# A change to a kernel

A Trainium2 kernel in raw Bass. Each change is traced through the code before it is run; then its result is given, and at the end why.

## The inputs

From the reference program:

~~~python
kernel_name = 'mk_flamingo_gated_d2_seqx_r2_3e72f8'
~~~

The reference program's inputs, by name, type and shape:

~~~text
x: float32 [2, 2048, 512]
ctx_1024: float32 [2, 154, 512]
mask_BxSxS2_ik0: int32 [2, 2048, 154]
g_xattn: float32 [2]
g_ffn: float32 [2]
L0_xattn_wq_w: float32 [512, 512]
L0_xattn_wk_w: float32 [512, 512]
L0_xattn_wv_w: float32 [512, 512]
L0_xattn_dense_w: float32 [512, 512]
L0_xattn_wq_b: float32 [512]
L0_xattn_wk_b: float32 [512]
L0_xattn_wv_b: float32 [512]
L0_xattn_dense_b: float32 [512]
L0_ffn_W1: float32 [512, 2048]
L0_ffn_b1: float32 [2048]
L0_ffn_W2: float32 [2048, 512]
L0_ffn_b2: float32 [512]
L1_xattn_Wq: float32 [512, 512]
L1_xattn_bq: float32 [512]
L1_xattn_Wk: float32 [512, 512]
L1_xattn_bk: float32 [512]
L1_xattn_Wv: float32 [512, 512]
L1_xattn_bv: float32 [512]
L1_xattn_qn_scale: float32 [512]
L1_xattn_qn_bias: float32 [512]
L1_xattn_kn_scale: float32 [512]
L1_xattn_kn_bias: float32 [512]
L1_xattn_vn_scale: float32 [512]
L1_xattn_vn_bias: float32 [512]
L1_xattn_Wo: float32 [512, 512]
L1_xattn_bo: float32 [512]
L1_ffn_w1: float32 [512, 2048]
L1_ffn_b1: float32 [2048]
L1_ffn_w2: float32 [2048, 512]
L1_ffn_b2: float32 [512]
~~~

## The kernel

This version passes the check below. Parts that the changes do not touch are left out, as marked.

~~~python
import concourse.bass as bass
from concourse import mybir
from concourse.alu_op_type import AluOpType as ALU
from contextlib import ExitStack
from dataclasses import dataclass
import numpy as np
DT = mybir.dt
F32, F32R, BF16, F16, I32 = DT.float32, DT.float32r, DT.bfloat16, DT.float16, DT.int32
ACT = mybir.ActivationFunctionType
AX = mybir.AxisListType
B, S, D = 2, 2048, 512
KEYS, HEADS, DH = 154, 16, 32
INNER = 2048
P = 128
KT = D // P
MT = INNER // P
GH = P // DH
CHUNK = 512
QT = CHUNK // P
# ... lines 20 to 26 left out
ROUND_256 = float(1.5 * 2 ** 15)
ROUND_4 = float(1.5 * 2 ** 21)
HALF_STEP = 0.125
ROUND_IN = ROUND_256 + HALF_STEP
# ... lines 31 to 39 left out
class Keys:
    hi: object
    lo: object
# ... lines 43 to 47 left out
class Named:
# ... lines 49 to 54 left out
    def sb(self, name, shape, dt=F32):
        return self.ctx.enter_context(self.nc.sbuf_tensor(f"{self.prefix}_{name}", shape, dt))
    def ps(self, name, shape, dt=F32):
        return self.ctx.enter_context(self.nc.psum_tensor(f"{self.prefix}_{name}", shape, dt))
    def sem(self, name):
        self.sems.append(self.nc.alloc_semaphore(f"{self.prefix}_{name}"))
        return self.sems[-1]
def constants_phase(nc, ident, ident_bf, gates, ident_dram, gates_dram):
    with ExitStack() as ctx:
        n = Named(nc, ctx, "const")
        loaded, cast = n.sem("loaded"), n.sem("cast")
        block = ctx.enter_context(nc.Block())
# ... lines 67 to 71 left out
        def _(act):
            act.wait_ge(loaded, 32)
            nc.scalar.activation(gates[:, :], gates[:, :], ACT.Tanh).then_inc(cast, 1)
            nc.scalar.activation(ident_bf[:, :], ident[:, :], ACT.Copy).then_inc(cast, 1)
def context_phase(nc, pre, w, ident, norm, wq, wd, keys):
    with ExitStack() as ctx:
        n = Named(nc, ctx, pre + "ctx")
        names = ("ctx", "wk", "wv", "wq", "wd")
        stage = [n.sb(f"stage_{x}", [P, 4 * D]) for x in names]
        ctx_s = [n.sb(f"ctx_{x}", [P, 4 * D], F32R) for x in ("hi", "lo")]
        wk_s = [n.sb(f"wk_{x}", [P, 4 * D], F32R) for x in ("hi", "lo")]
        wv_s = [n.sb(f"wv_{x}", [P, 4 * D], F32R) for x in ("hi", "lo")]
        split = [ctx_s, wk_s, wv_s, wq, wd]
        ctx_v = [x[:, :].rearrange("p (b k c) -> p b k c", b=B, k=KT) for x in ctx_s]
        nat = n.sb("nat", [P, 8, D])
        k_all = n.sb("k_all", [P, B, KT, KPAD])
        row_bias = n.sb("row_bias", [P, 2, D])
        col = n.sb("col", [P, 2, KT])
        v_norm = n.sb("v_norm", [P, 2, D])
# ... lines 91 to 94 left out
        ps = n.ps("ps", [P, 8, D])
# ... lines 96 to 107 left out
        block = ctx.enter_context(nc.Block())
        rows = [slice(DH * j, DH * (j + 1)) for j in range(GH)]
        @block.sync
        def _(sp):
            for st, src, sem in zip(stage, (w["ctxT"], w["wk"], w["wv"], w["wq"], w["wd"]), loaded):
# ... lines 113 to 128 left out
        def _(act):
            for i, (st, (hi, _)) in enumerate(zip(stage, split)):
                act.wait_ge(loaded[i], 32 if i == 0 else 16)
                nc.scalar.activation(hi[:, :], st[:, :], ACT.Copy).then_inc(hi_done, 1)
            if norm:
                act.wait_ge(small_loaded, small)
            for b in range(B):
                for t in range(KT):
# ... lines 137 to 142 left out
                    else:
                        nc.scalar.activation(k_all[:, b, t, :], src, ACT.Copy).then_inc(k_shifted, 1)
            act.wait_ge(zeroed, 4)
            for b in range(B):
                act.wait_ge(k_scaled, b + 1)
                nc.scalar.activation(keys.hi[:, b, :, :], k_all[:, b, :, :], ACT.Copy).then_inc(k_hi, 1)
                act.wait_ge(k_hi, b + 1)
                for j in range(GH):
                    nc.scalar.activation(keys.bd[rows[j], b, :, j, :], k_all[rows[j], b, :, 0:KEYS],
                                         ACT.Copy).then_inc(bd_done, 1)
                    nc.scalar.activation(keys.tail_hi[rows[j], b, :, j, :],
                                         k_all[rows[j], b, :, P:KPAD], ACT.Copy).then_inc(bd_done, 1)
        @block.gpsimd
        def _(pool):
# ... lines 157 to 160 left out
            if norm:
                nc.gpsimd.memset(minus_half[:, :], -0.5).then_inc(half_set, 1)
                pool.wait_ge(half_set, 1)
                for u in range(8):
                    pool.wait_ge(mv_done, u + 1)
                    nc.gpsimd.tensor_scalar(rstd[:, u:u + 1], mv[:, u, 1:2], HEAD_LN_EPS, None,
                                            ALU.add).then_inc(eps_added, 1)
# ... lines 168 to 171 left out
        def _(dve):
            for i, (st, (hi, lo)) in enumerate(zip(stage, split)):
                dve.wait_ge(hi_done, i + 1)
                nc.vector.tensor_tensor(lo[:, :], st[:, :], hi[:, :].bitcast(F32),
                                        ALU.subtract).then_inc(lo_done, 1)
            dve.wait_ge(small_loaded, small)
            for u in range(8):
                dve.wait_ge(proj_done, u + 1)
                nc.vector.tensor_tensor(nat[:, u, :], ps[:, u, :], row_bias[:, u // 4, :],
                                        ALU.add).then_inc(bias_added, 1)
# ... lines 182 to 186 left out
            if norm:
# ... lines 188 to 192 left out
                for i in range(4):
# ... lines 194 to 197 left out
                    nc.vector.tensor_tensor(nat[:, 4 + i, :], nat[:, 4 + i, :], v_norm[:, 1, :],
                                            ALU.add).then_inc(v_ready, 1)
# ... lines 200 to 214 left out
            for b in range(B):
                dve.wait_ge(k_hi, b + 1)
                nc.vector.tensor_tensor(keys.lo[:, b, :, :], k_all[:, b, :, :],
                                        keys.hi[:, b, :, :].bitcast(F32), ALU.subtract).then_inc(k_lo, 1)
# ... lines 219 to 225 left out
        def _(pe):
            for kind, weights in ((0, wk_s), (1, wv_s)):
                pe.wait_ge(lo_done, 2 + kind)
                for i in range(4):
                    for k in range(KT):
                        lhs = [x[:, i // 2, k, (i % 2) * P:(i % 2 + 1) * P] for x in ctx_v]
                        rhs = [x[:, k * D:(k + 1) * D] for x in weights]
# ... lines 233 to 245 left out
def attention_phase(nc, pre, w, ident, ident_bf, gate, norm, masked, wq, wd, keys, src, dst):
    with ExitStack() as ctx:
        n = Named(nc, ctx, pre + "att")
# ... lines 249 to 253 left out
        x_in = n.sb("x_in", [P, QT, D])
        xg = n.sb("xg", [P, QT, D])
        gate_bias = n.sb("gate_bias", [P, D])
        xT = [n.sb(f"xT_{x}", [P, KT, CHUNK], F32R) for x in ("hi", "lo")]
        cT = xT
        QB = 1 if norm else 2
        qT = [[n.sb(f"qT{i}_{x}", [P, KT, CHUNK], F32R) for x in ("hi", "lo")] for i in range(QB)]
# ... lines 261 to 272 left out
        if norm:
            q_rows = n.sb("q_rows", [P, D])
            qn = n.sb("qn", [P, QT, D])
# ... lines 276 to 307 left out
        block = ctx.enter_context(nc.Block())
# ... lines 309 to 315 left out
        def _(sp):
# ... lines 317 to 327 left out
            def load_residual(it):
                if it:
                    sp.wait_ge(stored, 16 * it)
                sp.dma_start(xg[:, :, :], src_v[it]).then_inc(xg_loaded, 16)
            def store(it):
                sp.wait_ge(y_done, QT * it + QT)
                sp.dma_start(dst_v[it], xg[:, :, :]).then_inc(stored, 16)
# ... lines 335 to 361 left out
        def _(pool):
# ... lines 363 to 368 left out
            def rstd_of(it, mv_done, eps_done, done, m, r, e):
                pool.wait_ge(mv_done, QT * it + QT)
                nc.gpsimd.tensor_tensor(r[:, :], m[:, :, 1], e, ALU.add).then_inc(eps_done, 1)
# ... lines 372 to 378 left out
            def add_gate_bias(it):
                pool.wait_ge(xg_loaded, 16 * it + 16)
                nc.gpsimd.tensor_tensor(xg[:, :, :], xg[:, :, :],
                                        gate_bias[:, :].unsqueeze(1).broadcast_to([P, QT, D]),
                                        ALU.add).then_inc(xg_done, 1)
# ... lines 384 to 394 left out
            nc.gpsimd.tensor_scalar(gate_bias[:, :], gate_bias[:, :], gate, None, ALU.mult)\
# ... lines 396 to 413 left out
        def _(act):
            act.wait_ge(consts_in, n_consts)
            for h in range(2):
                nc.scalar.activation(pick[:, h * KT:(h + 1) * KT, :],
                                     p_main[:, 0, h, :].rearrange("p (t c) -> p t c", c=P), ACT.Copy)\
                    .then_inc(pick_done, 1)
            act.wait_ge(pick_done, 2)
            def xT_front(it, ks):
                for k in ks:
                    act.wait_ge(xT_ps, KT * it + k + 1)
                    nc.scalar.activation(xT[0][:, k, :], bank[k % 2][:, :], ACT.Copy)\
# ... lines 425 to 430 left out
            def q_front_norm(it):
                for t in range(KT):
# ... lines 433 to 439 left out
                    nc.scalar.activation(qT[0][0][:, t, :], q_full[:, t % 2, :], ACT.Copy)\
                        .then_inc(q_hi, 1)
            def neg_front(it):
                act.wait_ge(neg_ps, it + 1)
                nc.scalar.activation(negT[:, :], sums[:, :], ACT.Copy, scale=-1.0)\
# ... lines 445 to 458 left out
            def c_evict(it, t):
# ... lines 460 to 462 left out
                nc.scalar.activation(c_sb[:, it % 2, t, :], values[:, :], ACT.Copy).then_inc(c_out, 1)
            def s_evict(it):
# ... lines 465 to 467 left out
                nc.scalar.activation(s_sb[:, :], sums[:, :], ACT.Copy).then_inc(s_out, 1)
            def cT_back(it, ts):
                for t in ts:
                    act.wait_ge(c_normed, KT * it + t + 1)
                    nc.scalar.activation(cT[0][:, t, :], c_sb[:, it % 2, t, :], ACT.Copy)\
# ... lines 473 to 507 left out
        def _(dve):
# ... lines 509 to 539 left out
            def q_front(it, ts):
                for t in ts:
                    hi, lo = qT[it % QB]
                    dve.wait_ge(q_hi, KT * it + t + 1)
                    nc.vector.scalar_tensor_tensor(lo[:, t, :], bank[t % 2][:, :],
                                                   q_col[:, 1, t:t + 1],
                                                   hi[:, t, :].bitcast(F32), ALU.add,
                                                   ALU.subtract).then_inc(q_lo, 1)
            def q_rows_front(it, qs):
                for q in qs:
                    dve.wait_ge(q_ps, QT * it + q + 1)
                    nc.vector.tensor_tensor(qn[:, q, :], bank[q % 2][:, :], q_rows[:, :], ALU.add)\
# ... lines 552 to 596 left out
            def y_back(it, q):
# ... lines 598 to 600 left out
                nc.vector.scalar_tensor_tensor(xg[:, q, :], bank[q % 2][:, :], gate, xg[:, q, :],
                                               ALU.mult, ALU.add).then_inc(y_done, 1)
# ... lines 603 to 668 left out
        def _(pe):
# ... lines 670 to 684 left out
            def q_front(it, ts):
                pe.wait_ge(xT_lo, KT * it + KT)
                for t in ts:
                    if t >= 2:
                        pe.wait_ge(q_row if norm else q_lo, KT * it + t - 1)
                    for k in range(KT):
                        if norm:
                            lhs = [x[:, k, t * P:(t + 1) * P] for x in xT]
                            rhs = [x[:, k * D:(k + 1) * D] for x in wq]
                        else:
                            lhs = [x[:, k * D + t * P:k * D + (t + 1) * P] for x in wq]
# ... lines 696 to 735 left out
            def scores_tail(it):
                b = it // CPB
                hi, lo = qT[it % QB]
# ... lines 739 to 741 left out
                for t in range(KT):
# ... lines 743 to 746 left out
                    hi_lo_matmul(nc, score[:, t, :], kt, [hi[:, t, :], lo[:, t, :]], not masked, False)
# ... lines 748 to 752 left out
            def scores_main(it, t):
# ... lines 754 to 756 left out
                k2 = (keys.hi, keys.lo)
# ... lines 758 to 807 left out
                for q in range(QT):
                    done = nc.tensor.matmul(sums[:, q * HEADS:(q + 1) * HEADS],
                                            s_sb[:, q * P:(q + 1) * P], gather[:, :],
                                            start=True, stop=True)
                done.then_inc(sT_ps, 1)
            def recips(it, ts):
                for t in ts:
                    pe.wait_ge(widened, KT * it + t + 1)
                    if t < 2 and it + 2 < NCH:
                        pe.wait_ge(q_row if norm else q_lo, KT * (it + 2) + t + 3)
                    elif t < 2 and it:
                        pe.wait_ge(y_done, QT * (it - 1) + 3 + t)
                    elif norm and it + 2 < NCH:
                        pe.wait_ge(q_filled, KT * (it + 2) + t + 1)
                    else:
                        pe.wait_ge(c_normed, KT * it + t - 1)
                    for q in range(QT):
                        done = nc.tensor.transpose(bank[t % 2][:, q * P:(q + 1) * P],
                                                   r_wide[:, t % RB, q, :],
                                                   ident[:, :])
                    done.then_inc(rT_ps, 1)
            def y_back(it, i):
                q, k = i // KT, i % KT
                if i == 0:
                    pe.wait_ge(cT_lo, KT * it + KT)
                if k == 0 and q >= 2:
                    pe.wait_ge(y_done, QT * it + q - 1)
                done = hi_lo_matmul(nc, bank[q % 2][:, :], [x[:, k, q * P:(q + 1) * P] for x in cT],
                                    [x[:, k * D:(k + 1) * D] for x in wd], k == 0, k == KT - 1)
                if k == KT - 1:
                    done.then_inc(y_ps, 1)
            pe.wait_ge(pick_done, 2)
            xT_front(0, range(KT))
            q_front(0, range(KT))
            if norm:
                qT_front(0)
            for m in range(NM):
                max_of(0, m)
            for it in range(NCH):
                more = it < last
                if more:
                    xT_front(it + 1, (0, 1))
                neg_front(it)
                scores_tail(it)
                if more:
                    xT_front(it + 1, (2, 3))
                scores_tail_max(it)
                scores_main(it, 0)
                if it:
                    sums_front(it - 1)
                if more:
                    q_front(it + 1, (0, 1))
                scores_main(it, 1)
                values_of(it, 0)
                if more:
                    q_front(it + 1, (2, 3))
                scores_main(it, 2)
                values_of(it, 1)
                scores_main(it, 3)
                if it:
                    recips(it - 1, (0, 1))
                values_of(it, 2)
                if more and norm:
                    qT_front(it + 1)
                if it:
                    recips(it - 1, (2, 3))
                for m in range(NM):
                    if more:
                        max_of(it + 1, m)
                    if m == 1:
                        values_of(it, 3)
                    if it and m >= 2:
                        y_back(it - 1, m - 2)
                if it:
                    y_back(it - 1, 14)
                    y_back(it - 1, 15)
            sums_front(last)
            recips(last, range(KT))
            for i in range(KT * QT):
                y_back(last, i)
# ... lines 888 to 896 stand in the diff
        LAG, HB, AB = 3, 4, 3
        h = [n.sb(f"h_{x}", [P, HB, CHUNK], F32R) for x in ("hi", "lo")]
        b1 = n.sb("b1", [P, MT])
        out_bias = n.sb("out_bias", [P, D])
        stats, mv, rstd = n.sb("stats", [P, QT, 6]), n.sb("mv", [P, QT, 2]), n.sb("rstd", [P, QT])
        minus_half, eps = n.sb("minus_half", [P, QT]), n.sb("eps", [P, QT])
        hold = n.sb("hold", [P, 1])
        full = n.sb("full", [P, 2, CHUNK])
        if quantised:
            grid = n.sb("grid", [P, 2, CHUNK])
# ... lines 907 to 917 stand in the diff
        x_stats, x_mv, x_eps, x_rstd, x_norm = (n.sem(s) for s in
                                                ("x_stats", "x_mv", "x_eps", "x_rstd", "x_norm"))
        xT_ps, xT_hi, xT_lo = n.sem("xT_ps"), n.sem("xT_hi"), n.sem("xT_lo")
        h_ps, h_full, h_hi, h_lo = (n.sem(s) for s in ("h_ps", "h_full", "h_hi", "h_lo"))
        gridded, ends, slope, dist, lerp, added, rounded = (n.sem(s) for s in (
            "gridded", "ends", "slope", "dist", "lerp", "added", "rounded"))
        h_used = n.sem("h_used")
        y_bias, y_round, y_done = n.sem("y_bias"), n.sem("y_round"), n.sem("y_done")
        xg_done, stored = n.sem("xg_done"), n.sem("stored")
        block = ctx.enter_context(nc.Block())
        last = NCH - 1
        src_v = src.rearrange("(c q p) n -> c p q n", q=QT, p=P)
        dst_v = dst.rearrange("(c q p) n -> c p q n", q=QT, p=P)
        w1_v = w["w1"].rearrange("(k p) (m c) -> m p k c", p=P, c=P)
        w2_v = w["w2"].rearrange("(m p) n -> m p n", p=P)
        @block.sync
        def _(sp):
            def load(it):
                if it:
                    sp.wait_ge(xT_ps, KT * it)
                sp.dma_start(x_in[:, :, :], src_v[it]).then_inc(x_loaded, 16)
            def load_residual(it):
                if it:
                    sp.wait_ge(stored, 16 * it)
                sp.dma_start(xg[:, :, :], src_v[it]).then_inc(xg_loaded, 16)
            def store(it):
# ... lines 944 to 956 stand in the diff
            weights(0)
            load_residual(0)
            for m in range(1, MT):
                weights(m)
                if m == MT // 2:
                    load(1)
            for it in range(NCH):
                if it + 2 < NCH:
                    load(it + 2)
                store(it)
                if it < last:
                    load_residual(it + 1)
            sp.wait_ge(stored, 16 * NCH)
        @block.gpsimd
        def _(pool):
            nc.gpsimd.memset(minus_half[:, :], -0.5).then_inc(half_set, 1)
            if quantised:
                nc.gpsimd.memset(grid_bias[:, 0:1], -ROUND_4).then_inc(half_set, 1)
                nc.gpsimd.memset(grid_bias[:, 1:2], 0.25 - ROUND_4).then_inc(half_set, 1)
                nc.gpsimd.memset(grid_bias[:, 2:3], TO_GRID).then_inc(half_set, 1)
                nc.gpsimd.memset(grid_bias[:, 3:4], ROUND_256).then_inc(half_set, 1)
                nc.gpsimd.memset(grid_bias[:, 4:5], -ROUND_256).then_inc(half_set, 1)
            nc.gpsimd.memset(eps[:, :], LN_EPS).then_inc(half_set, 1)
            pool.wait_ge(half_set, 7 if quantised else 2)
            pool.wait_ge(small_in, 32)
            def rstd_of(it):
                pool.wait_ge(x_mv, QT * it + QT)
                nc.gpsimd.tensor_tensor(rstd[:, :], mv[:, :, 1], eps[:, :], ALU.add).then_inc(x_eps, 1)
                pool.wait_ge(x_eps, it + 1)
                nc.gpsimd.tensor_tensor(rstd[:, :], rstd[:, :], minus_half[:, :], ALU.pow)\
                    .then_inc(x_rstd, 1)
# ... lines 988 to 994 stand in the diff
                pool.wait_ge(xg_loaded, 16 * it + 16)
                nc.gpsimd.tensor_tensor(xg[:, :, :], xg[:, :, :],
                                        out_bias[:, :].unsqueeze(1).broadcast_to([P, QT, D]),
                                        ALU.add).then_inc(xg_done, 1)
            def slope_of(u):
                pool.wait_ge(ends, 2 * (u + 1))
                nc.gpsimd.tensor_tensor(at_next[:, u % 2, :], at_next[:, u % 2, :],
                                        at_grid[:, u % AB, :], ALU.subtract).then_inc(slope, 1)
            if not quantised:
                nc.gpsimd.tensor_scalar(out_bias[:, :], out_bias[:, :], gate, None, ALU.mult)\
                    .then_inc(bias_done, 1)
                pool.wait_ge(bias_done, 1)
            rstd_of(0)
            weights_lo(0)
            if not quantised:
                residual(0)
            for it in range(NCH):
                if it and not quantised:
                    residual(it)
                for m in range(MT):
                    if it == 0 and m + 1 < MT:
                        weights_lo(m + 1)
                    if quantised:
                        slope_of(MT * it + m)
                    if m == 8 and it < last:
                        rstd_of(it + 1)
        @block.scalar
        def _(act):
            act.wait_ge(small_in, 32)
            if quantised:
                act.wait_ge(half_set, 7)
            def xT_front(it, ks):
                if it:
                    act.wait_ge(h_ps, MT * it)
                for k in ks:
                    act.wait_ge(xT_ps, KT * it + k + 1)
                    nc.scalar.activation(xT[0][:, k, :], tr[k % 2][:, :], ACT.Copy)\
                        .then_inc(xT_hi, 1)
            def relu_hi(u):
                act.wait_ge(h_ps, u + 1)
                if u >= 2:
                    act.wait_ge(h_lo, u - 1)
                nc.scalar.activation(full[:, u % 2, :], hid[u % 2][:, :], ACT.Relu,
                                     bias=b1[:, u % MT:u % MT + 1]).then_inc(h_full, 1)
                act.wait_ge(h_full, u + 1)
                if u >= HB:
                    act.wait_ge(h_used, u - HB + 1)
                nc.scalar.activation(h[0][:, u % HB, :], full[:, u % 2, :], ACT.Copy)\
                    .then_inc(h_hi, 1)
            def gelu_ends(u):
                act.wait_ge(h_full, u + 1)
                if u >= 2:
                    act.wait_ge(dist, u - 1)
                nc.scalar.activation(grid[:, u % 2, :], full[:, u % 2, :], ACT.Identity,
                                     bias=grid_bias[:, 2:3]).then_inc(gridded, 1)
                act.wait_ge(gridded, u + 1)
                if u >= 2:
                    act.wait_ge(added, u - 1)
                if u >= AB:
                    act.wait_ge(h_lo, u - AB + 1)
                nc.scalar.activation(at_grid[:, u % AB, :], grid[:, u % 2, :], ACT.Gelu,
                                     bias=grid_bias[:, 0:1]).then_inc(ends, 1)
                nc.scalar.activation(at_next[:, u % 2, :], grid[:, u % 2, :], ACT.Gelu,
                                     bias=grid_bias[:, 1:2]).then_inc(ends, 1)
            def rounded_hi(u):
                act.wait_ge(added, u + 1)
                nc.scalar.activation(at_grid[:, u % AB, :], at_grid[:, u % AB, :], ACT.Identity,
                                     bias=grid_bias[:, 3:4]).then_inc(rounded, 1)
                act.wait_ge(rounded, u + 1)
                if u >= HB:
                    act.wait_ge(h_used, u - HB + 1)
                nc.scalar.activation(h[0][:, u % HB, :], at_grid[:, u % AB, :], ACT.Identity,
# ... lines 1067 to 1074 stand in the diff
            for it in range(NCH):
                for m in range(MT):
                    u = MT * it + m
                    turn = m == MT - 1 and it < last
                    if it == 0 and m + 1 < MT:
                        weights_hi(m + 1)
                    if turn:
                        xT_front(it + 1, (0, 1))
                    if quantised:
                        gelu_ends(u)
                    else:
                        relu_hi(u)
                    if turn:
                        xT_front(it + 1, (2, 3))
                    if quantised and u:
                        rounded_hi(u - 1)
            if quantised:
                rounded_hi(MT * NCH - 1)
# ... lines 1093 to 1101 stand in the diff
                    nc.vector.bn_stats(stats[:, q, :], x_in[:, q, :]).then_inc(x_stats, 1)
                dve.wait_ge(x_stats, QT * it + QT)
                nc.vector.memset(hold[:, :], 0.0)
                for q in range(QT):
                    nc.vector.bn_aggr(mv[:, q, :], stats[:, q, :]).then_inc(x_mv, 1)
            def norm_apply(it):
                dve.wait_ge(x_rstd, it + 1)
                for q in range(QT):
                    nc.vector.tensor_scalar(x_in[:, q, :], x_in[:, q, :], mv[:, q, 0:1],
                                            rstd[:, q:q + 1], ALU.subtract, ALU.mult)\
                        .then_inc(x_norm, 1)
            def xT_front(it, ks):
                for k in ks:
                    dve.wait_ge(xT_hi, KT * it + k + 1)
                    nc.vector.tensor_tensor(xT[1][:, k, :], tr[k % 2][:, :],
                                            xT[0][:, k, :].bitcast(F32), ALU.subtract)\
                        .then_inc(xT_lo, 1)
            def relu_lo(u):
                dve.wait_ge(h_hi, u + 1)
                nc.vector.tensor_tensor(h[1][:, u % HB, :], full[:, u % 2, :],
                                        h[0][:, u % HB, :].bitcast(F32), ALU.subtract)\
                    .then_inc(h_lo, 1)
            def round_hidden(u):
                dve.wait_ge(h_ps, u + 1)
                if u >= 2:
                    dve.wait_ge(lerp, u - 1)
                nc.vector.tensor_scalar(full[:, u % 2, :], hid[u % 2][:, :],
                                        b1[:, u % MT:u % MT + 1], ROUND_IN, ALU.add, ALU.add)\
                    .then_inc(h_full, 1)
            def gelu(u):
                s = u % 2
                dve.wait_ge(gridded, u + 1)
                nc.vector.scalar_tensor_tensor(full[:, s, :], grid[:, s, :], ROUND_256 - ROUND_4,
                                               full[:, s, :], ALU.add, ALU.subtract)\
                    .then_inc(dist, 1)
                dve.wait_ge(dist, u + 1)
                dve.wait_ge(slope, u + 1)
                nc.vector.scalar_tensor_tensor(at_next[:, s, :], full[:, s, :], HALF_STEP,
                                               at_next[:, s, :], ALU.add, ALU.mult)\
                    .then_inc(lerp, 1)
                dve.wait_ge(lerp, u + 1)
                nc.vector.scalar_tensor_tensor(at_grid[:, u % AB, :], at_next[:, s, :], -4.0,
                                               at_grid[:, u % AB, :], ALU.mult, ALU.add)\
                    .then_inc(added, 1)
            def rounded_lo(u):
                dve.wait_ge(h_hi, u + 1)
                nc.vector.scalar_tensor_tensor(h[1][:, u % HB, :], at_grid[:, u % AB, :], -ROUND_256,
                                               h[0][:, u % HB, :].bitcast(F32), ALU.add,
                                               ALU.subtract).then_inc(h_lo, 1)
            def y_plain(it):
                dve.wait_ge(xg_done, it + 1)
                dve.wait_ge(h_used, MT * it + MT)
                for q in range(QT):
                    nc.vector.scalar_tensor_tensor(xg[:, q, :], acc[q][:, :], gate, xg[:, q, :],
                                                   ALU.mult, ALU.add).then_inc(y_done, 1)
            def y_add_bias(it):
                dve.wait_ge(h_used, MT * it + MT)
# ... lines 1159 to 1174 stand in the diff
            xT_front(0, range(KT))
            for it in range(NCH):
                for m in range(MT):
                    u = MT * it + m
                    turn = m == MT - 1 and it < last
                    if quantised:
                        round_hidden(u)
                        if turn:
                            rounded_lo(u - 2)
                            xT_front(it + 1, (0, 1))
                        if u:
                            gelu(u - 1)
                        if turn:
                            xT_front(it + 1, (2, 3))
                            rounded_lo(u - 1)
                        elif u >= 2 and not (it and m == 0):
                            rounded_lo(u - 2)
                        if it and m == 1:
                            y_add_bias(it - 1)
                        if it and 2 <= m < 2 + QT:
                            y_rounded(it - 1, m - 2)
                    else:
                        if turn:
                            xT_front(it + 1, (0, 1))
                        relu_lo(u)
                        if turn:
                            xT_front(it + 1, (2, 3))
                        if it and m == 1:
                            y_plain(it - 1)
                    if it < last:
                        if m == 7:
                            norm_stats(it + 1)
                        if m == 10:
                            norm_apply(it + 1)
            if quantised:
                gelu(MT * NCH - 1)
                rounded_lo(MT * NCH - 2)
                rounded_lo(MT * NCH - 1)
                y_add_bias(last)
                for q in range(QT):
                    y_rounded(last, q)
            else:
                y_plain(last)
        @block.tensor
        def _(pe):
            def xT_front(it, ks):
                pe.wait_ge(x_norm, QT * it + QT)
                for k in ks:
                    if k >= 2:
                        pe.wait_ge(xT_lo, KT * it + k - 1)
                    elif it:
                        pe.wait_ge(xT_lo, KT * it + k - 1)
                    for q in range(QT):
                        done = nc.tensor.transpose(tr[k % 2][:, q * P:(q + 1) * P],
                                                   x_in[:, q, k * P:(k + 1) * P], ident[:, :])
                    done.then_inc(xT_ps, 1)
            def first_product(it, m):
                u = MT * it + m
                if it == 0:
                    pe.wait_ge(w_lo, 2 * m + 2)
                if u >= 2:
                    pe.wait_ge(h_full, u - 1)
                for k in range(KT):
                    if m == 0:
                        pe.wait_ge(xT_lo, KT * it + k + 1)
                    done = hi_lo_matmul(nc, hid[u % 2][:, :],
                                        [x[:, m, k * P:(k + 1) * P] for x in w1],
                                        [x[:, k, :] for x in xT], k == 0, k == KT - 1)
                done.then_inc(h_ps, 1)
            def second_product(it, m):
                u = MT * it + m
                pe.wait_ge(h_lo, u + 1)
                for q in range(QT):
                    if m == 0 and it:
                        pe.wait_ge(y_bias if quantised else y_done, QT * (it - 1) + q + 1)
                    done = hi_lo_matmul(nc, acc[q][:, :],
                                        [x[:, u % HB, q * P:(q + 1) * P] for x in h],
                                        [x[:, m, :] for x in w2], m == 0, m == MT - 1)
                done.then_inc(h_used, 1)
            xT_front(0, range(KT))
            for it in range(NCH):
                for m in range(MT):
# ... lines 1257 to 1259 left out
                    elif it and m < 2:
                        second_product(it - 1, MT - 2 + m)
                    if m == MT - 2 and it < last:
# ... lines 1263 to 1265 left out
                second_product(it, MT - 3)
            second_product(last, MT - 2)
            second_product(last, MT - 1)
def flamingo_kernel(nc, d, out):
    with ExitStack() as ctx:
        sb = lambda name, shape, dt=F32: ctx.enter_context(nc.sbuf_tensor(name, shape, dt))
        ident, ident_bf = sb("ident", [P, P]), sb("ident_bf", [P, P], BF16)
        gates = sb("gates", [P, 4])
        streams = [nc.dram_tensor(f"stream{i}", [B * S, D], F32).ap() for i in range(3)]
        constants_phase(nc, ident, ident_bf, gates, d["ident"], d["gates"])
        stream = d["x"]
        for layer in range(2):
            pre = f"l{layer}_"
            w = {k[3:]: v for k, v in d.items() if k.startswith(pre)}
            w |= {k: d[k] for k in ("ctxT", "pick", "e_main", "e_tail", "gather", "mask", "maskT")}
            norm = layer == 1
            with ExitStack() as att:
                asb = lambda name, shape, dt: att.enter_context(nc.sbuf_tensor(pre + name, shape, dt))
                wq = [asb(f"wq_{x}", [P, KT * D], F32R) for x in ("hi", "lo")]
                wd = [asb(f"wd_{x}", [P, KT * D], F32R) for x in ("hi", "lo")]
                keys = Keys(asb("k_hi", [P, B, KT, KPAD], F32R), asb("k_lo", [P, B, KT, KPAD], F32R),
# ... lines 1287 to 1289 left out
                            asb("v_main", [P, B, D], F32), asb("v_tail", [P, B, KT, P], F32))
                context_phase(nc, pre, w, ident, norm, wq, wd, keys)
                attention_phase(nc, pre, w, ident, ident_bf, gates[:, layer:layer + 1], norm,
# ... lines 1293 to 1295 left out
            ffn_phase(nc, pre, w, ident, gates[:, 2 + layer:3 + layer], layer == 1, stream, to)
            stream = to
def kernel(**inputs):
# ... lines 1299 to 1304 left out
    d = {"x": a["x"].reshape(B * S, D), "ident": np.eye(P, dtype=f32)}
    d["gates"] = rows(np.concatenate([a["g_xattn"], a["g_ffn"]]))
    c = a["ctx_1024"].transpose(0, 2, 1)
    ctxT = np.zeros((B, D, 2 * P), f32)
# ... lines 1309 to 1336 left out
    for layer, names in enumerate((("wq_w", "wk_w", "wv_w", "dense_w", "wq_b", "wk_b", "wv_b", "dense_b"),
# ... lines 1338 to 1344 left out
        ffn = ("W1", "b1", "W2", "b2") if layer == 0 else ("w1", "b1", "w2", "b2")
        w1, b1, w2, b2 = (a[f"L{layer}_ffn_{x}"] for x in ffn)
        d |= {p + "w1": w1, p + "b1": cols(b1), p + "w2": w2, p + "b2_rows": rows(b2)}
# ... lines 1348 to 1359 left out
    out = nc.dram_tensor("out", [B * S, D], F32, kind="ExternalOutput").ap()
    flamingo_kernel(nc, aps, out)
    r = run_bass_kernel_spmd(nc, [{f"in_{k}": np.ascontiguousarray(v) for k, v in d.items()}], core_ids=[0])
    return r.results[0]["out"].reshape(B, S, D)
~~~

## The check

Each version is built for the chip and then run in the instruction-level simulator with its race detector on. The run must end, and the outputs must be finite and agree with the reference within bounds. A version can fail by a data race, a semaphore race, a deadlock, NaN or inf, wrong values, a read of memory that it has not written, or a refusal by the build. The simulator fills memory that was never written with NaN and refuses most reads of bytes that still belong to an earlier tile.

## Change 1, to the kernel above

~~~diff
--- before.py
+++ after.py
@@ -888,9 +888,11 @@
 def ffn_phase(nc, pre, w, ident, gate, quantised, src, dst):
     with ExitStack() as ctx:
         n = Named(nc, ctx, pre + "ffn")
-        w1 = [n.sb(f"w1_{x}", [P, MT, KT * P], F32R) for x in ("hi", "lo")]
-        w2 = [n.sb(f"w2_{x}", [P, MT, D], F32R) for x in ("hi", "lo")]
-        stage = n.sb("stage", [P, 2, D])
+        with ExitStack() as shared:
+            w_raw = shared.enter_context(nc.sbuf_tensor(pre + "ffn_w_raw", [P, 2, MT, D], F32))
+        w1_lo, w2_lo = n.sb("w1_lo", [P, MT, KT * P], F32R), n.sb("w2_lo", [P, MT, D], F32R)
+        w1 = [n.sb("w1_hi", [P, MT, KT * P], F32R), w1_lo]
+        w2 = [n.sb("w2_hi", [P, MT, D], F32R), w2_lo]
         x_in = n.sb("x_in", [P, QT, D])
         xg = n.sb("xg", [P, QT, D])
         xT = [n.sb(f"xT_{x}", [P, KT, CHUNK], F32R) for x in ("hi", "lo")]
@@ -907,11 +909,13 @@
             at_grid = n.sb("at_grid", [P, AB, CHUNK])
             at_next = n.sb("at_next", [P, 2, CHUNK])
             grid_bias = n.sb("grid_bias", [P, 5])
-            y_more = n.sb("y_more", [P, 2, D])
+            y_at = n.sb("y_at", [P, QT, D])
         acc = [n.ps(f"acc{i}", [P, 512]) for i in range(QT)]
         hid = [n.ps(f"hid{i}", [P, 512]) for i in range(2)]
         tr = [n.ps(f"tr{i}", [P, 512]) for i in range(2)]
-        small_in, w1_in, w2_in = n.sem("small_in"), n.sem("w1_in"), n.sem("w2_in")
+        WB = 4
+        small_in = n.sem("small_in")
+        w1_in, w2_in = ([n.sem(f"{x}_in{i}") for i in range(WB)] for x in ("w1", "w2"))
         w_hi, w_lo = n.sem("w_hi"), n.sem("w_lo")
         x_loaded, half_set, bias_done = n.sem("x_loaded"), n.sem("half_set"), n.sem("bias_done")
         xg_loaded = n.sem("xg_loaded")
@@ -944,13 +948,13 @@
                 sp.wait_ge(y_done, QT * it + QT)
                 sp.dma_start(dst_v[it], xg[:, :, :]).then_inc(stored, 16)
             def weights(m):
-                if m:
-                    sp.wait_ge(w_lo, 2 * m - 1)
-                sp.dma_start(stage[:, 0, :].rearrange("p (k c) -> p k c", k=KT), w1_v[m])\
-                    .then_inc(w1_in, 16)
-                if m:
-                    sp.wait_ge(w_lo, 2 * m)
-                sp.dma_start(stage[:, 1, :], w2_v[m]).then_inc(w2_in, 16)
+                if m >= WB:
+                    sp.wait_ge(w_hi, 2 * (m - WB) + 1)
+                sp.dma_start(w_raw[:, 0, m, :].rearrange("p (k c) -> p k c", k=KT),
+                             w1_v[m]).then_inc(w1_in[m % WB], 16)
+                if m >= WB:
+                    sp.wait_ge(w_hi, 2 * (m - WB) + 2)
+                sp.dma_start(w_raw[:, 1, m, :], w2_v[m]).then_inc(w2_in[m % WB], 16)
             load(0)
             sp.dma_start(b1[:, :], w["b1"]).then_inc(small_in, 16)
             sp.dma_start(out_bias[:, :], w["b2_rows"]).then_inc(small_in, 16)
@@ -988,7 +992,7 @@
             def weights_lo(m):
                 for i, wt in enumerate((w1, w2)):
                     pool.wait_ge(w_hi, 2 * m + i + 1)
-                    nc.gpsimd.tensor_tensor(wt[1][:, m, :], stage[:, i, :],
+                    nc.gpsimd.tensor_tensor(wt[1][:, m, :], w_raw[:, i, m, :],
                                             wt[0][:, m, :].bitcast(F32), ALU.subtract)\
                         .then_inc(w_lo, 1)
             def residual(it):
@@ -1067,8 +1071,8 @@
                                      bias=grid_bias[:, 4:5]).then_inc(h_hi, 1)
             def weights_hi(m):
                 for i, (wt, ready) in enumerate(((w1, w1_in), (w2, w2_in))):
-                    act.wait_ge(ready, 16 * (m + 1))
-                    nc.scalar.activation(wt[0][:, m, :], stage[:, i, :], ACT.Copy)\
+                    act.wait_ge(ready[m % WB], 16 * (m // WB + 1))
+                    nc.scalar.activation(wt[0][:, m, :], w_raw[:, i, m, :], ACT.Copy)\
                         .then_inc(w_hi, 1)
             weights_hi(0)
             xT_front(0, range(KT))
@@ -1093,9 +1097,6 @@
         @block.vector
         def _(dve):
             dve.wait_ge(small_in, 32)
-            y_at = [stage[:, 0, :], stage[:, 1, :]]
-            if quantised:
-                y_at += [y_more[:, 0, :], y_more[:, 1, :]]
             def norm_stats(it):
                 dve.wait_ge(x_loaded, 16 * it + 16)
                 for q in range(QT):
@@ -1159,16 +1160,16 @@
                 if it:
                     dve.wait_ge(y_done, QT * it)
                 for q in range(QT):
-                    nc.vector.tensor_tensor(y_at[q], acc[q][:, :], out_bias[:, :], ALU.add)\
+                    nc.vector.tensor_tensor(y_at[:, q, :], acc[q][:, :], out_bias[:, :], ALU.add)\
                         .then_inc(y_bias, 1)
             def y_rounded(it, q):
                 dve.wait_ge(y_bias, QT * it + q + 1)
-                nc.vector.tensor_scalar(y_at[q], y_at[q], ROUND_256, ROUND_256, ALU.add,
+                nc.vector.tensor_scalar(y_at[:, q, :], y_at[:, q, :], ROUND_256, ROUND_256, ALU.add,
                                         ALU.subtract).then_inc(y_round, 1)
                 dve.wait_ge(y_round, QT * it + q + 1)
                 if q == 0:
                     dve.wait_ge(xg_loaded, 16 * it + 16)
-                nc.vector.scalar_tensor_tensor(xg[:, q, :], y_at[q], gate, xg[:, q, :],
+                nc.vector.scalar_tensor_tensor(xg[:, q, :], y_at[:, q, :], gate, xg[:, q, :],
                                                ALU.mult, ALU.add).then_inc(y_done, 1)
             norm_stats(0)
             norm_apply(0)
~~~

### Trace

1. The diff, in order.
   - Allocation: `stage` [P,2,D] goes. `w_raw` [P,2,MT,D] F32 is allocated inside an inner `ExitStack` that closes at once. Then `w1_lo`, `w2_lo`, the two hi tensors and the rest are allocated.
   - `y_more` [P,2,D] becomes `y_at` [P,QT,D].
   - `w1_in`, `w2_in` become lists of four semaphores each, with `WB = 4`.
   - `weights(m)` on SP: new destinations `w_raw[:, 0 or 1, m, :]`, new waits on `w_hi`, new increments.
   - `weights_lo` on Pool reads `w_raw`; `weights_hi` on ScalarE reads `w_raw` and waits on the list.
   - VectorE: the `y_at` list over `stage` and `y_more` goes; `y_add_bias` and `y_rounded` index the new tensor.

2. Where does `w_raw` lie? It takes 2\*16\*512\*4 = 65,536 bytes per partition, and it is released before `w1_lo` is allocated. `w1_lo` is 16\*512\*4 = 32,768 bytes and `w2_lo` the same, allocated next, back to back. With released space handed out again from the same start, `w1_lo` covers bytes 0 to 32,767 of `w_raw` and `w2_lo` covers 32,768 to 65,535. `w_raw[:, 0, m, :]` starts at 2048m, as does `w1_lo[:, m, :]`. `w_raw[:, 1, m, :]` starts at 32,768 + 2048m, as does `w2_lo[:, m, :]`. For m = 0, 7, 15 the offsets in the first half are 0, 14,336 and 30,720 on both sides. Row m of a raw weight therefore shares bytes with row m of its own lo part and with nothing else. The hi tensors lie after both. The allocator's own code is not printed, so the exact placement rests on that reuse.

3. Does the aliasing destroy data before its last reader? For w1 of row m the chain is:
   - SP DMA writes the row and increments `w1_in[m % WB]`.
   - ScalarE waits `16 * (m // WB + 1)`, reads the row into `wt[0][:, m, :]` and increments `w_hi`.
   - Pool waits `w_hi` at 2m + i + 1, reads row and hi, and writes lo over the row.

   ScalarE's read has completed when its increment fires. Pool's write is elementwise on identical bytes within one instruction, each core on its own 16 partitions, so each element is read before its result replaces it. No later instruction reads the raw value: `weights_hi(m)` and `weights_lo(m)` run once per m, in the first chunk only. The row has no raw reader left.

4. Does PE read lo bytes too early, while they are still raw? `first_product(0, m)` waits `w_lo` at 2m + 2: 2 for m = 0, 16 for m = 7, 32 for m = 15. Pool is the only writer of `w_lo`, two per m. That covers `w1_lo[m]` and `w2_lo[m]`. `second_product(it, m)` waits `h_lo` at u + 1, which requires `h_ps` of u, hence `first_product` of u and its `w_lo` wait. Later chunks follow on PE's own order. DMA writes row m once, before Pool touches it, so nothing overwrites a finished lo row.

5. Can a DMA for one row land on a row in use? Rows have distinct m, so there are no slots to reuse. m = 4 writes bytes 8192 to 10,239, while m = 0 uses 0 to 2047. The wait removed from SP (`w_lo` at 2m - 1 and 2m) protected a two-slot stage that no longer exists.

6. Are the semaphore values unambiguous? `w1_in[0]` serves m = 0, 4, 8, 12. The DMA of m = 4 is issued after `w_hi >= 1`, which ScalarE raises only after `w1_in[0] >= 16`. The DMA of m = 8 waits `w_hi >= 9`, raised after `w1_in[0] >= 32`. The DMA of m = 15 on index 3 waits `w_hi >= 23`, raised by row 11 after 48, and ScalarE then waits for 64. For w2, m = 4 waits `w_hi >= 2`, raised after `w2_in[0] >= 16`; m = 15 waits 24. At most one DMA per semaphore is in flight. The Trainium skill's DMA page warns that two in-flight DMAs sharing one semaphore can satisfy a wait early, and wants one semaphore per in-flight slot; four rows ahead on four semaphores meets that.

7. `w_hi` itself: only ScalarE increments it, order w1 then w2 per m, so 2m + 1 and 2m + 2 name the right copies. Pool's read of DMA-written bytes is ordered through ScalarE's wait and increment.

8. Can SP hang? SP issues `weights(0)` to `weights(3)` without waiting. `weights(4)` needs `w_hi` 1 and 2, from `weights_hi(0)`, which needs only row 0. `weights(8)` needs 9 and 10 from `weights_hi(4)`, which ScalarE issues in its trip m = 3. That trip depends on hidden rows up to 2, all loadable. `load(1)` comes after `weights(8)` and waits `xT_ps >= 4`, met at the start; VectorE first needs it at m = 7. `weights(15)` needs `w_hi` 24 from row 11, issued at trip 10. The dependency always points to lower rows.

9. Does `y_at` keep its guards? `y_add_bias(it)` writes four slices after `y_done >= QT * it`, so all readers of the prior chunk have finished; for it = 1 that is 4, for the last (7) it is 28. `y_rounded` waits `y_bias` and then `y_round` before each dependent read. Slices q = 0..3 fit QT = 4. When `quantised` is false the name is unbound, but both functions are called only in the quantised branches. Stage's former sharing between DMA and VectorE disappears.

10. Space: the quantised layer loses 4096 (`stage`) and 4096 (`y_more`), gains 8192 (`y_at`). Its total is 204 KiB of large tensors (weights 131,072; x_in, xg 16,384; xT 16,384; h 16,384; out_bias 2048; full, grid, at_next 12,288; at_grid 6144; y_at 8192 = 208,896 bytes) plus about 1050 small bytes with the identities and gates: some 209,950. The Trainium skill's SBUF page gives about 208 KiB usable, 212,992 bytes, so it fits with about 3 KB for padding. `w_raw` is gone before the rest is allocated. If it were not overlaid, 64 KiB more would not fit, but it is released. Plain layer: 4096 less.

11. Semaphores: six more per FFN phase, 40 by the printed names. `Named` records them in `sems`; what its omitted lines do with them is not visible, and the per-core count of 256 is not shown to be reached. Operands: Pool reads and writes SBUF only, output still F32R, hi still bitcast to F32; ScalarE and DMA operands keep shape [P, 512].

12. Entering the phase, the first DMA into `w_raw` falls on bytes of the earlier phase. Every phase ends its `Block` before the next begins, as did the old stage and weights.

13. Forecast: the riskiest new access is Pool's write of `wt[1][:, m, :]` over `w_raw[:, i, m, :]`; `pool.wait_ge(w_hi, 2 * m + i + 1)` closes it, and PE's `pe.wait_ge(w_lo, 2 * m + 2)` closes the read after it. The remaining doubt is placement and the unseen semaphore bookkeeping. A pass is expected.

Verdict before the run: it passes the check (chance of passing: 86 in 100).

### Result

The version passed the check. It also gave the right result on a Trainium2 chip.

## Why change 1 passed

A near version failed with a semaphore race:

~~~text
SemaphoreRace: Activation (I-5096) waits for semaphore $101 l0_ffn_w1_in >= 16, which can be met by SP (I-4894) (incremented it to 16) and also by SP (I-4907) (incremented it to 112): on hardware the wait may pass after either.
~~~

From that version to this one:

~~~diff
--- before.py
+++ after.py
@@ -914,5 +914,7 @@
         hid = [n.ps(f"hid{i}", [P, 512]) for i in range(2)]
         tr = [n.ps(f"tr{i}", [P, 512]) for i in range(2)]
-        small_in, w1_in, w2_in = n.sem("small_in"), n.sem("w1_in"), n.sem("w2_in")
+        WB = 4
+        small_in = n.sem("small_in")
+        w1_in, w2_in = ([n.sem(f"{x}_in{i}") for i in range(WB)] for x in ("w1", "w2"))
         w_hi, w_lo = n.sem("w_hi"), n.sem("w_lo")
         x_loaded, half_set, bias_done = n.sem("x_loaded"), n.sem("half_set"), n.sem("bias_done")
@@ -947,7 +949,11 @@
                 sp.dma_start(dst_v[it], xg[:, :, :]).then_inc(stored, 16)
             def weights(m):
+                if m >= WB:
+                    sp.wait_ge(w_hi, 2 * (m - WB) + 1)
                 sp.dma_start(w_raw[:, 0, m, :].rearrange("p (k c) -> p k c", k=KT),
-                             w1_v[m]).then_inc(w1_in, 16)
-                sp.dma_start(w_raw[:, 1, m, :], w2_v[m]).then_inc(w2_in, 16)
+                             w1_v[m]).then_inc(w1_in[m % WB], 16)
+                if m >= WB:
+                    sp.wait_ge(w_hi, 2 * (m - WB) + 2)
+                sp.dma_start(w_raw[:, 1, m, :], w2_v[m]).then_inc(w2_in[m % WB], 16)
             load(0)
             sp.dma_start(b1[:, :], w["b1"]).then_inc(small_in, 16)
@@ -1066,5 +1072,5 @@
             def weights_hi(m):
                 for i, (wt, ready) in enumerate(((w1, w1_in), (w2, w2_in))):
-                    act.wait_ge(ready, 16 * (m + 1))
+                    act.wait_ge(ready[m % WB], 16 * (m // WB + 1))
                     nc.scalar.activation(wt[0][:, m, :], w_raw[:, i, m, :], ACT.Copy)\
                         .then_inc(w_hi, 1)
~~~

The change could most easily have broken at the weight loads, which now run ahead of their reader. Row m and row m + 4 share one semaphore. `sp.wait_ge(w_hi, 2 * (m - WB) + 1)` holds back the second DMA until ScalarE has passed its wait for the first and copied that row. For m = 4 the wait is `w_hi` 1, which ScalarE raises only after `w1_in[0]` reached 16. For w2 the `+ 2` line does the same.

The near version had one `w1_in` and no SP wait in `weights`. Its message says ScalarE's wait for 16 can be met by I-4894 (to 16) or by I-4907 (to 112). As 112 = 7 \* 16, this is the seventh increment on that semaphore. The old stage kernel allowed a single semaphore because `sp.wait_ge(w_lo, 2 * m - 1)` kept one w1 load in flight.

The deciding rule is in the message, and the Trainium skill's DMA page agrees: engine completions of a later DMA can fill the count of an earlier wait, so each in-flight slot with a wait of its own needs its own semaphore.

The overlay of `w_raw` holds through `pool.wait_ge(w_hi, 2 * m + i + 1)` before the lo write, and `pe.wait_ge(w_lo, 2 * m + 2)` before the matmul.

The trace in hindsight. The forecast was right. Step 6 decided it: at most one DMA per semaphore is in flight, with thresholds 1, 9 and 23 for rows 4, 8 and 15. The sums recount: 208,896 bytes of large tensors, 40 printed FFN semaphores. Step 2 rested on an inference about the allocator, step 11 on the left-out lines of `Named`, and step 12 partly on left-out code. The build and both runs settle that the space fits and the semaphores suffice. They do not show the exact offset of `w_raw`; that placement remains likely.

To carry over. When a change lets weight DMAs run several rows ahead, check for each semaphore that the next DMA is issued only after the waiter has passed the previous one's count, or after the previous one's increments have all landed; separate semaphores alone do not suffice once they are reused.
